# A change to a kernel

A Trainium2 kernel in raw Bass. Each change is traced through the code before it is run; then its result is given, and at the end why.

## The inputs

From the reference program:

~~~python
kernel_name = 'mk_gnn_resnorm_d2_gnn_r8_6564ee'
_drawn_inputs = setup_inputs
def setup_inputs(seed: int=0):
    np.random.seed(seed)
    _w = jnp.asarray
    def _rec_inputs():
        import jax
        import jax.numpy as jnp
        _gk = jax.random.key(seed)
        x = -0.000202 + 1 * jax.random.normal(jax.random.fold_in(_gk, 1), (12500, 256), jnp.float32)
        src = jax.random.randint(jax.random.fold_in(_gk, 2), (200000,), 0, 12500, jnp.int32)
        dst = jax.random.randint(jax.random.fold_in(_gk, 3), (200000,), 0, 12500, jnp.int32)
        _o = jnp.argsort(dst, stable=True)
        src = src[_o]
        dst = dst[_o]
        return (x, src, dst)
    x, src, dst = _rec_inputs()
    def _L0_gnn_setup():
        import jax, jax.numpy as jnp
        import numpy as np
        N_NODES = 3125
        N_EDGES = 50000
        D = 256
        key = jax.random.key(seed)
        k1, k2, k3, k4, k5 = jax.random.split(key, 5)
        feat = jax.random.normal(k1, (N_NODES, D), dtype=jnp.float32)
        src = jax.random.randint(k2, (N_EDGES,), 0, N_NODES, dtype=jnp.int32)
        dst = jax.random.randint(k3, (N_EDGES,), 0, N_NODES, dtype=jnp.int32)
        a = float(np.sqrt(6.0 / (D + D)))
        W1 = jax.random.uniform(k4, (D, D), minval=-a, maxval=a, dtype=jnp.float32)
        W2 = jax.random.uniform(k5, (D, D), minval=-a, maxval=a, dtype=jnp.float32)
        b = jnp.zeros((D,), dtype=jnp.float32)
        return {'feat': feat, 'W1': W1, 'W2': W2, 'b': b, 'src': src, 'dst': dst}
    _L0_gnn_all = _L0_gnn_setup()
    _L0_gnn_in = {k: v for k, v in _L0_gnn_all.items() if k in ('W1', 'W2', 'b')}
    del _L0_gnn_all
    def _L1_gnn_setup():
        import jax, jax.numpy as jnp
        import numpy as np
        N_NODES = 12500
        N_EDGES = 200000
        IN_DIM = 256
        OUT_DIM = 256
        key = jax.random.key(seed)
        k1, k2, k3 = jax.random.split(key, 3)
        x = jax.random.normal(k1, (N_NODES, IN_DIM), dtype=jnp.float32)
        limit = 0.1 * np.sqrt(6.0 / (IN_DIM + OUT_DIM))
        W = jax.random.uniform(k2, (OUT_DIM, IN_DIM), dtype=jnp.float32, minval=-limit, maxval=limit)
        b = jnp.zeros((OUT_DIM,), dtype=jnp.float32)
        edge_index = jax.random.randint(k3, (2, N_EDGES), 0, N_NODES, dtype=jnp.int64)
        return {'x': x, 'W': W, 'b': b, 'edge_index': edge_index}
    _L1_gnn_all = _L1_gnn_setup()
    _L1_gnn_in = {k: v for k, v in _L1_gnn_all.items() if k in ('W', 'b')}
    del _L1_gnn_all
    return {'x': x, 'src': src, 'dst': dst, 'L0_gnn_W1': _L0_gnn_in['W1'], 'L0_gnn_W2': _L0_gnn_in['W2'], 'L0_gnn_b': _L0_gnn_in['b'], 'L1_gnn_W': _L1_gnn_in['W'], 'L1_gnn_b': _L1_gnn_in['b']}
def setup_inputs(seed=0):
    import zlib
    import numpy as np
    out = dict(_drawn_inputs(seed))
    spreads = {'L0_gnn_b': (0.0, 0.8), 'L1_gnn_b': (0.0, 0.1)}
    factors = {'L0_gnn_W2': 3.893}
    for name, (base, spread) in spreads.items():
        noise = np.random.default_rng([zlib.crc32(name.encode()), seed]).standard_normal(out[name].shape)
        drawn = base * np.exp(spread * noise) if base else spread * noise
        out[name] = jnp.asarray(drawn.astype(out[name].dtype))
    for name, factor in factors.items():
        out[name] = (out[name] * factor).astype(out[name].dtype)
    return out
~~~

## The kernel

This version passes the check below. Parts that the changes do not touch are left out, as marked.

~~~python
import concourse.bass as bass
from concourse import mybir
from contextlib import ExitStack
F32, BF16, I32, U8 = mybir.dt.float32, mybir.dt.bfloat16, mybir.dt.int32, mybir.dt.uint8
ALU = mybir.AluOpType
ACT = mybir.ActivationFunctionType
AX = mybir.AxisListType
P = 128
D = 256
KF = D // P
NODES = 12500
EDGES = 200000
NW = -(-NODES // P)
NPAD = NW * P
LAST_ROWS = NODES - (NW - 1) * P
ROUNDS = NW // 2
U = 32
TILES = ROUNDS * U
GT = 8
# ... lines 20 to 23 left out
ACC_W = NW + 1
BLOCKS = -(-TILES // P)
FULL_TILES = EDGES // P
LAST_EDGES = EDGES - FULL_TILES * P
LAST_BLOCK_TILES = TILES - (BLOCKS - 1) * P
# ... lines 29 to 36 left out
GPB = P // GT
LAST_K = 1
# ... lines 39 to 43 left out
ENDS = ROUNDS - 1
AHEAD = 3
HOTS = 4
SUMS = 4
# ... lines 48 to 50 left out
KEPT = 6
KEPT_ROUNDS = ROUNDS - 2
KEPT_TILES = KEPT * KEPT_ROUNDS
UNIT = 3
# ... lines 55 to 65 left out
LATE_BLOCKS = 4
LAST_NODE = (NW - LATE_BLOCKS) * P
# ... lines 68 to 72 left out
HANDS = (ROUNDS - 3) // 2
HAND_U = U - 1
HAND_ROWS = 32
EXTRA_U = HAND_U - 1
EXTRA_ROWS = 16
SPAN = 4
SPANS = (ROUNDS - 1) // SPAN - 1
# ... lines 80 to 82 left out
def gnn(nc, x, src, dst, w1, w2, b0, wl, b1, out):
    table = [nc.dram_tensor("scaled_x", (NPAD, D), F32, kind="Internal").ap(),
# ... lines 85 to 90 left out
    with ExitStack() as ctx:
        def sb(name, shape, dt=F32):
            return ctx.enter_context(nc.sbuf_tensor(name, shape, dt))
# ... lines 94 to 96 left out
        acc = big[:, :].rearrange("p (w f) -> p w f", w=ACC_W)
# ... lines 98 to 136 left out
        bounds = sb("bounds", [P, 2, BLOCKS])
        gmin = sb("gmin", [BLOCKS, GPB])
        gmax = sb("gmax", [BLOCKS, GPB])
        floor_i = sb("floor_i", [BLOCKS, GPB], I32)
        floor_late = sb("floor_late", [BLOCKS, GPB // GR, GR - LAST_K - 1], I32)
        floor_f = sb("floor_f", [BLOCKS, GPB])
# ... lines 143 to 151 stand in the diff
        root = sb("root", [P, NW])
        columns = sb("columns", [P, P])
        hand_rows = [src_lo[:, n * 2 * D:(n + 1) * 2 * D] for n in range(2)]
        hand_src = [columns[0:1, :].bitcast(I32), between[0:1, :].bitcast(I32)]
        extra_rows = src_lo[:, 2 * 2 * D:3 * 2 * D]
        extra_src = [lower[0:1, 0:P // 2].bitcast(I32), ones[0:1, 0:P // 2].bitcast(I32)]
        w1_s = sb("w1_s", [P, KF, D])
        w2_s = sb("w2_s", [P, KF, D])
        pair_counts = [w[:, :, :].rearrange("p k n -> p (k n)").rearrange("p (b n) -> p b n", n=P) for w in (w1_s, w2_s)]
# ... lines 161 to 175 stand in the diff
        out_last = [out_ones[n][:, 0:D] for n in range(2)]
        wl_s = [a_t[n][:, 0, :, :] for n in range(2)]
        e = [sb(f"e{n}", [P, D]) for n in range(2)]
        step_rows = [e[n][:, 0:HI] for n in range(2)]
        scal = sb("scal", [P, 8])
        pair_src = [e[0][:, n * AHEAD_TILES:(n + 1) * AHEAD_TILES] for n in range(LATE_BLOCKS)]
        pair = [scal[:, 2 * n:2 * n + 2] for n in range(4)]
        stats = sb("stats", [P, 2, 6])
        mv = sb("mv", [P, 2, 2])
        banks = ctx.enter_context(nc.psum_tensor("banks", [P, 8, 512], F32))
        def group_sum(buf):
            return banks[:, buf, 0:DW]
# ... lines 188 to 190 left out
        project = [banks[:, 6, s * D:(s + 1) * D] for s in range(2)]
        project_last = [banks[:, SUMS - 1, s * D:(s + 1) * D] for s in range(2)]
# ... lines 193 to 252 left out
        x_in = [sem(f"x_in{n}") for n in range(2)]
# ... lines 254 to 263 left out
        var_ready = sem("var_ready")
# ... lines 265 to 282 left out
        def node_no(layer, m):
            return layer * ROUNDS + m
        def unit_place(n):
# ... lines 286 to 291 stand in the diff
            return layer * HANDS + h
        def act_hand_no(layer, h):
            return layer * FEW + h
        def one_row(layer, start):
            return table[layer].bitcast(U8).rearrange("n (a b) -> a (n b)", a=1)[:, bass.ds(start, ROW_BYTES)]
        @block.sync
        def _(sp):
# ... lines 299 to 302 left out
            sp.dma_start(hand_sources, src[0:(ROUNDS - 1) * U * P].rearrange("(i t) -> i t", t=U * P)[:, EXTRA_U * P:U * P]
                         ).then_inc(sources_in, 16)
            sp.wait_ge(edges_padded, 1)
            for n, edges in enumerate((src, dst)):
                whole = (BLOCKS - 1) * P
                v = nat_i[n].rearrange("p (b e) -> p b e", b=BLOCKS)
                sp.dma_start(v[:, 0:BLOCKS - 1, :],
                             edges[0:whole * P].rearrange("(b p e) -> p b e", p=P, e=P)).then_inc(edges_loaded[n], 16)
                sp.dma_start(v[0:FULL_TILES - whole, BLOCKS - 1, :],
                             edges[whole * P:FULL_TILES * P].rearrange("(p e) -> p e", e=P)).then_inc(edges_loaded[n], 16)
                sp.dma_start(v[FULL_TILES - whole:FULL_TILES - whole + 1, BLOCKS - 1, 0:LAST_EDGES],
                             edges[FULL_TILES * P:EDGES].rearrange("(p e) -> p e", p=1)).then_inc(edges_loaded[n], 16)
            def load_x_chunk(first, end):
                if end * D > NAT_AT:
                    sp.wait_ge(x_padded, 1)
                whole = min(end, NW - 1)
                sp.dma_start(x_all[:, first:whole, :],
                             x[first * P:whole * P, :].rearrange("(w p) f -> p w f", p=P)).then_inc(x_loaded, 16)
                if end == NW:
                    sp.dma_start(x_all[0:LAST_ROWS, NW - 1, :], x[(NW - 1) * P:NODES, :]).then_inc(x_loaded, 16)
# ... lines 323 to 329 left out
            def pass_bases():
                sp.wait_ge(ints_made, 1)
                sp.dma_start(base_dram.rearrange("(b j) -> b j", b=BLOCKS), gmin_i[:, :]).then_inc(ints_stored, 16)
                sp.wait_ge(ints_stored, 16)
                sp.dma_start(base_row[:, :], base_dram.rearrange("(a n) -> a n", a=1)).then_inc(bases_loaded, 16)
            def store_kept(n):
                place, half = unit_place(n), n % (KEPT // UNIT)
# ... lines 337 to 352 left out
                    load_first_places()
            sp.wait_ge(counts_whole, 2)
# ... lines 355 to 368 stand in the diff
                    sp.dma_start(table[1][bass.ds(w * P, P), :], rows[s]).then_inc(stored[s], 16)
                elif isinstance(w, int) and w == NW - 1:
                    sp.dma_start(out[w * P:NODES, :], rows[s][0:LAST_ROWS, :]).then_inc(stored[s], 16)
                else:
                    sp.dma_start(out[bass.ds(w * P, P), :], rows[s]).then_inc(stored[s], 16)
# ... lines 374 to 395 stand in the diff
                for g, w in enumerate((w1_s, w2_s)):
                    sp.dma_start(w[:, :, :].rearrange("p k n -> p (k n)"), pair_dram[:, g * KF * D:(g + 1) * KF * D]
                                 ).then_inc(weights_loaded, 16)
            def layer_end(layer):
                for s in range(2):
                    sp.wait_ge(stored[s], 16 * ((layer + 1) * ROUNDS + 1))
                if layer == 0:
                    sp.sem_inc(table1_whole, 1)
            def sum_rows(layer, s, w):
                sp.dma_start(sums_t[:, s, :], sums_dram[layer][bass.ds(w * P, P), :]).then_inc(sums_in, 16)
# ... lines 406 to 413 left out
            def load_hand_src(layer, h):
                sp.dma_start(hand_src[0], row_bytes[bass.ds(2 * h, 1), 1, :]).then_inc(hand_src_in[0], 16)
# ... lines 416 to 440 left out
            def extra_part(j, part):
# ... lines 442 to 445 left out
                _, starts = nc.values_load_multi_w_load_instructions(
                    extra_src[0][:, first:first + EXTRA_ROWS], engines=[mybir.EngineType.SP], min_val=0,
                    max_val=(NODES - 1) * ROW_BYTES,
                    skip_runtime_bounds_check_because="a source is a node's number, as for the gathers")
                if part == 3 and not (isinstance(j, int) and j == SPANS):
                    load_extra_src(j + 1)
                if part == 0 and not (isinstance(j, int) and j == 1):
# ... lines 453 to 457 left out
            def pass_extra(j):
                sp.wait_ge(extra_in, 16 * P * j)
# ... lines 460 to 466 stand in the diff
                    load_places(i + 2)
                if hand is not None:
# ... lines 469 to 478 stand in the diff
                for c in range(len(X_CHUNKS)):
                    sp.wait_ge(table_stored[c], 16)
                sp.wait_ge(ring_ones, 1)
                sp.wait_ge(ints_stored, 48)
                for layer in range(2):
                    with_kept = layer == 0
                    for s in range(2):
                        load_x(layer, 0, s, s)
                    load_hand_src(layer, 1)
                    if with_kept:
                        load_places(1)
                        load_kept(1)
# ... lines 491 to 533 stand in the diff
                        store(layer, ROUNDS - 1, NW - 2 + s, s, out_last)
                    layer_end(layer)
            with sp.Else():
                sp.wait_ge(acc_zeroed, 1)
                for n in range(2):
                    sp.dma_start(sums_dram[n][0:NPAD, :].rearrange("(p w) f -> p (w f)", p=P),
                                 big[:, 0:NW * DW]).then_inc(sums_zeroed, 16)
                    sp.dma_start(sums_dram[n][NPAD:NPAD + P, :], big[:, NW * DW:ACC_W * DW]).then_inc(sums_zeroed, 16)
                for layer in range(2):
                    sp.wait_ge(tile_over, (layer + 1) * TILES + 1)
                    for s in range(2):
                        load_x(layer, 0, s, s)
# ... lines 546 to 555 stand in the diff
                        store(layer, ROUNDS - 1, NW - 2 + s, s)
                    layer_end(layer)
        @block.gpsimd
        def _(g):
            nc.gpsimd.iota(lane[:, :], pattern=[[0, 1]], base=0, channel_multiplier=1,
                           allow_small_or_imprecise_dtypes=True).then_inc(consts_made, 1)
            nc.gpsimd.iota(floor_i[:, :], pattern=[[2 * P, GPB // GR], [0, GR]], base=-2 * P,
                           channel_multiplier=2 * P * (GPB // GR)).then_inc(consts_made, 1)
            nc.gpsimd.iota(floor_late[:, :, :], pattern=[[2 * P, GPB // GR], [0, GR - LAST_K - 1]], base=0,
                           channel_multiplier=2 * P * (GPB // GR)).then_inc(consts_made, 1)
# ... lines 566 to 584 left out
            def gather_round(layer, i, n, end=U, first=0, ahead=True, whole_at=None, kept_at=None):
                g.wait_ge(idx_ready, layer * ROUNDS + i + 1)
                g.sem_inc(gather_turn, 1)
                for q in range(4):
# ... lines 589 to 591 left out
                    rows = table[layer]
                    if whole_at is not None and q < whole_at:
                        rows = rows[0:LAST_NODE, :]
# ... lines 595 to 603 left out
            def gather_kept(n):
# ... lines 605 to 609 left out
                g.indirect_dma_start(early[place][:, t * D:(t + 1) * D], None, x,
                                     bass.IndirectOffsetOnAxis(ap=sources, axis=0)).then_inc(early_in[place], 16)
# ... lines 612 to 619 left out
            for u in range(KEPT):
                g.indirect_dma_start(ring[:, u, 0:D], None, x,
                                     bass.IndirectOffsetOnAxis(ap=src_col[:, u:u + 1], axis=0)).then_inc(rows_in[u], 16)
# ... lines 623 to 642 left out
            with g.Else():
# ... lines 644 to 651 left out
                for layer in range(2):
                    if layer == 1:
                        g.wait_ge(table1_whole, 1)
                    with g.Fori(0, TILES) as t:
                        g.wait_ge(one_idx_ready, layer * TILES + t + 1)
                        g.sem_inc(gather_turn, 1)
                        g.indirect_dma_start(ring[:, 0, 0:D], None, table[layer],
                                             bass.IndirectOffsetOnAxis(ap=idx[:, 0, 0:1], axis=0)).then_inc(row_in, 16)
# ... lines 660 to 667 left out
        def _(act):
# ... lines 669 to 703 left out
            for c, (first, end) in enumerate(X_CHUNKS):
                if c % 2 == 1:
                    act.wait_ge(table_stored[c], 16)
                    whole = big[:, first * D:end * D].rearrange("p (w f) -> p w f", f=D)
                    last = nc.scalar.copy(whole, zeros[:, :].unsqueeze(2).to_broadcast([P, end - first, D]))
            last.then_inc(acc_zeroed_act, 1)
            def next_idx(layer, i, n):
# ... lines 711 to 714 left out
                nc.scalar.copy(idx[:, idx_buf(layer, n + 1), :],
                               src_col[:, bass.ds(first, U)]).then_inc(idx_ready, 1)
# ... lines 717 to 721 left out
            def take_sums(m, sums):
                act.sem_inc(act_turn, 1)
                nc.scalar.copy(halves[:, :, 0, :], sums[:, :, 0:D]).then_inc(sums_taken, 1)
            def take_turned(layer, m):
                parts = 2 if layer == 0 else 1
                for s in range(2):
                    act.wait_ge(halves_turned, 2 * node_no(layer, m) + s + 1)
                    if s == 0:
                        act.wait_ge(projected, 2 * node_no(layer, m) + 2)
# ... lines 731 to 733 left out
            def norm_root(m):
                act.wait_ge(square_ready, m + 1)
                nc.scalar.activation(pair[2], pair[1], ACT.Sqrt).then_inc(norm_ready, 1)
            def var_root(layer, m):
                act.wait_ge(var_ready, node_no(layer, m) + 1)
                nc.scalar.activation(pair[3], mv[:, :, 1], ACT.Sqrt, bias=epsilon[:, 0:1]).then_inc(var_rooted, 1)
# ... lines 740 to 743 left out
            def load_hand_src(layer, h):
                i = 2 * h + 1 if layer else SPAN * h + 1
                nc.scalar.dma_start(hand_src[1], row_bytes[bass.ds(i, 1), 1, :]).then_inc(hand_src_in[1], 16)
# ... lines 747 to 794 left out
            def round_(layer, i, n, sums, ended, last=False, hand=None, share=0, passed=None, extra=None):
                parts = 2 if layer else 1
                first_row = share * parts * HAND_ROWS
                load_next = (share + 1) * parts == P // HAND_ROWS and not (isinstance(hand, int) and
                                                                         hand == (HANDS if layer else FEW))
                if hand is not None:
                    if share == 0:
                        hand_loaded(layer, hand)
                    starts = load_starts(layer, hand, share * parts, load_next and parts == 1)
                if passed is not None:
                    pass_hand(layer, passed)
                if hand is not None:
                    if share == 0:
                        hand_free(layer, hand)
# ... lines 809 to 820 stand in the diff
                if hand is not None and parts == 2:
                    starts = load_starts(layer, hand, share * parts + 1, load_next)
                    hand_block(layer, first_row, 2, starts)
                if sums:
                    take_turned(layer, i - 1)
                if last and layer == 0:
                    norm_root(i - 1)
                elif last:
                    var_root(layer, i - 1)
                if hand is not None:
                    hand_block(layer, first_row, 3, starts)
                if extra is not None:
                    extra_part(*extra)
# ... lines 834 to 882 left out
            with act.Else():
                for layer in range(2):
                    with act.Fori(0, TILES) as t:
                        act.wait_ge(tile_over, layer * TILES + t + 1)
                        act.sem_inc(act_turn, 1)
                        nc.scalar.copy(idx[:, 0, 0:1], src_col[:, bass.ds(t, 1)]).then_inc(one_idx_ready, 1)
                    with act.Fori(0, ROUNDS) as m:
                        if layer == 1:
                            act.wait_ge(sums_in, 32 * (node_no(layer, m) + 1))
# ... lines 892 to 895 left out
        def _(v):
# ... lines 897 to 932 left out
            nc.vector.memset(x_all[:, NW - 1, :], 0.0).then_inc(x_padded, 1)
# ... lines 934 to 958 left out
            nc.vector.reciprocal(r[:, :], root[:, :]).then_inc(r_made, 1)
# ... lines 960 to 986 left out
            nc.vector.tensor_copy(base_row_f[:, :], block_row[:, :]).then_inc(bases_float, 1)
# ... lines 988 to 1069 left out
            nc.vector.memset(big[:, NW * D:ACC_W * DW], 0.0)
# ... lines 1071 to 1076 left out
                    for g in range(1, AHEAD):
                        group_hot(g * GT, g)
# ... lines 1079 to 1084 stand in the diff
                v.wait_ge(groups_done, group_no(layer, i, k) + 1)
                for n in range(2):
                    here = big[:, bass.ds((block + n) * DW, DW)]
# ... lines 1088 to 1106 stand in the diff
                if layer == 0:
                    v.wait_ge(projected, 2 * m + 4)
                    for s in range(2):
                        nc.vector.scalar_tensor_tensor(e[s][:, :], results[s], mask[:, s:s + 1], b0_s[:, :],
                                                       ALU.mult, ALU.add)
                    ordered()
                    for s in range(2):
                        nc.vector.scalar_tensor_tensor(e[s][:, :], e[s][:, :], 0.01, e[s][:, :], ALU.mult, ALU.max)
                    ordered()
                    for s in range(2):
                        nc.vector.tensor_tensor_reduce(out=rows[s], in0=e[s][:, :], in1=e[s][:, :], scale=1.0,
                                                       scalar=0.0, op0=ALU.mult, op1=ALU.add,
                                                       accum_out=scal[:, 2 + s:3 + s])
                    ordered()
                    v.sem_inc(square_ready, 1)
                else:
                    nc.vector.tensor_scalar(pair[0], sums[:, :, D], 1.0, None, ALU.add)
                    ordered()
                    nc.vector.reciprocal(pair[1], pair[0])
# ... lines 1126 to 1133 stand in the diff
                    v.wait_ge(projected, NW + 2 * m + 4)
                    for s in range(2):
                        nc.vector.scalar_tensor_tensor(rows[s], results[s], scal[:, 2 + s:3 + s], e[s][:, :],
                                                       ALU.mult, ALU.add)
                    ordered()
            def moments(layer, m, xs=x_now, rows=out_now):
                if layer == 0:
# ... lines 1141 to 1150 stand in the diff
                    nc.vector.bn_stats(stats[:, s, :], rows[s])
                ordered()
                for s in range(2):
                    nc.vector.bn_aggr(mv[:, s, :], stats[:, s, :])
                ordered()
                v.sem_inc(var_ready, 1)
            def norm(layer, m, rows=out_now):
                v.wait_ge(var_rooted, node_no(layer, m) + 1)
                nc.vector.reciprocal(pair[3], pair[3])
                ordered()
                for s in range(2):
# ... lines 1162 to 1168 stand in the diff
                    if find and k == FIND_K + 1:
                        find_r(i + 1)
                        ordered()
                        group_hot_scaled(i + 1, (k + AHEAD) % HOTS)
                    elif not last or k == 0:
                        group_hot(first_tile, (k + AHEAD) % HOTS)
                    if find and k == FIND_K:
                        make_places(i + 1)
                    add_group(layer, i, k, block)
                    if k < GR - 1:
# ... lines 1179 to 1195 stand in the diff
            v.wait_ge(flag_made, 1)
            disordered = v.value_load(flag[0:1, 0:1], min_val=0, max_val=1)
            with v.If(disordered == 0):
                v.wait_ge(acc_zeroed_act, 1)
                ordered()
# ... lines 1201 to 1224 stand in the diff
                        group_hot(TILES + 2 * GT, AHEAD_HOTS[2])
            with v.Else():
# ... lines 1227 to 1229 left out
                for layer in range(2):
                    with v.Fori(0, TILES) as t:
                        n = layer * TILES + t
                        v.wait_ge(tile_over, n + 1)
                        nc.vector.tensor_copy(scal[:, 5:6], dst_col[:, bass.ds(t, 1)]).then_inc(dcol_ready, 1)
# ... lines 1235 to 1242 left out
                        nc.vector.tensor_scalar(scal[:, 6:7], scal[:, 6:7], 0.0, None, ALU.is_equal)
                        nc.vector.tensor_tensor(scal[:, 7:8], scal[:, 5:6], dump_row[:, :], ALU.subtract)
                        ordered()
                        nc.vector.scalar_tensor_tensor(scal[:, 7:8], scal[:, 7:8], scal[:, 6:7], dump_row[:, :],
                                                       ALU.mult, ALU.add)
                        ordered()
                        nc.vector.tensor_copy(idx[:, 0, 1:2], scal[:, 7:8])
                        v.wait_ge(combined, n + 1)
                        nc.vector.tensor_copy(ring[:, 1, 0:DW], banks[:, 1, 0:DW])
                        ordered()
                        v.sem_inc(comb_ready, 1)
# ... lines 1254 to 1261 stand in the diff
        def _(pe):
            pe.sem_inc(hot_used, 2)
# ... lines 1264 to 1266 left out
            def turn_edges(n):
                pe.wait_ge(edges_float, n + 1)
                for b in range(BLOCKS):
                    rows = P if b < BLOCKS - 1 else LAST_BLOCK_TILES
                    last = nc.tensor.transpose(banks[:, 4 * n + b // 4, (b % 4) * P:(b % 4) * P + rows],
                                               nat[n][0:rows, b * P:(b + 1) * P], ident[0:rows, 0:rows])
# ... lines 1273 to 1327 left out
            def products(layer, m, results=project):
                weights = (w1_s, w2_s) if layer == 0 else (wt_s,)
                for s in range(2):
                    pe.wait_ge(a_ready[s], node_no(layer, m) + 1)
# ... lines 1332 to 1349 left out
            def add_last_pair(k):
                pe.wait_ge(weights_loaded, 128)
                for b in range(LATE_BLOCKS):
                    rows = LAST_ROWS if b == LATE_BLOCKS - 1 else P
                    results = (out_t, out_ones)[b // 2][b % 2]
                    pe.wait_ge(out_ready[b % 2], ROUNDS - 1 + b // 2)
# ... lines 1356 to 1358 left out
            def round_(layer, i, finish, end=U, with_kept=False, find=False, last_one=False, over=None, h=0, plain=0, spans=None):
                for k in range(GR):
# ... lines 1361 to 1364 left out
                    for u in tiles:
# ... lines 1366 to 1378 left out
                        elif u == EXTRA_U and spans is not None:
                            pe.wait_ge(rows_in[u], 16 * ((SPAN - 1) * spans[0] + ROUNDS + spans[1] + 1))
# ... lines 1381 to 1463 left out
~~~

## The check

Each version is built for the chip and then run in the instruction-level simulator with its race detector on. The run must end, and the outputs must be finite and agree with the reference within bounds. A version can fail by a data race, a semaphore race, a deadlock, NaN or inf, wrong values, a read of memory that it has not written, or a refusal by the build. The simulator fills memory that was never written with NaN and refuses most reads of bytes that still belong to an earlier tile.

## Change 1, to the kernel above

~~~diff
--- before.py
+++ after.py
@@ -143,9 +143,7 @@
         gmin_i = sb("gmin_i", [BLOCKS, GPB], I32)
         bad = sb("bad", [BLOCKS, 4])
         flag = sb("flag", [1, 1], I32)
-        base_row = sb("base_row", [1, BLOCKS * GPB], I32)
         block_row = sb("block_row", [1, BLOCKS * GPB], I32)
-        base_row_f = sb("base_row_f", [1, BLOCKS * GPB])
         here_mask = sb("here_mask", [P, 2, GROUPS])
         r = sb("r", [P, NW])
         r_kept = sb("r_kept", [P, KEPT * (KEPT_ROUNDS + 1)])
@@ -161,15 +159,18 @@
         wt_s = sb("wt_s", [P, KF, D])
         b0_s = sb("b0_s", [P, D])
         b1_s = sb("b1_s", [P, D])
-        x_t = [sb(f"x_t{n}", [P, D]) for n in range(2)]
+        x_space = sb("x_space", [P, 4, D])
+        x_t = [[x_space[:, 2 * n + s, :] for s in range(2)] for n in range(2)]
         a_t = [sb(f"a_t{n}", [P, 2, KF, P]) for n in range(2)]
         out_t = [sb(f"out_t{n}", [P, DW]) for n in range(2)]
         out_now = [out_t[n][:, 0:D] for n in range(2)]
+        base_row = out_t[0][0:1, 0:BLOCKS * GPB].bitcast(I32)
+        base_row_f = out_t[1][0:1, 0:BLOCKS * GPB]
         sums_space = sb("sums_space", [P, KEPT * NW])
         sums_t = sums_space[:, 0:2 * DW].rearrange("p (s f) -> p s f", s=2)
         block_hot = sums_space[:, :].rearrange("p (b t n) -> p b t n", b=2, t=UNIT)
-        hand_sources = x_t[0][0:ROUNDS - 1, 0:2 * P].bitcast(I32)
-        x_now = [x_t[n][:, :] for n in range(2)]
+        hand_sources = x_t[0][0][0:ROUNDS - 1, 0:2 * P].bitcast(I32)
+        x_now = x_t[0]
         x_last = [sums_space[:, n * D:(n + 1) * D] for n in range(2)]
         mask_last = sb("mask_last", [P, 2])
         out_ones = [dst_col[:, n * DW:(n + 1) * DW] for n in range(2)]
@@ -286,6 +287,8 @@
             return (n + PLACE_TURN) % UNITS
         def units_at(place):
             return len(range((place - PLACE_TURN) % UNITS, KEPT_UNITS, UNITS))
+        def x_count(layer, buf, turn):
+            return 32 * (layer * (ROUNDS // 2 + 1 - buf) + turn + 1)
         def idx_buf(layer, i):
             return (layer * ROUNDS + i) % 2
         def hand_no(layer, h):
@@ -355,14 +358,14 @@
             sp.dma_start(pair_dram, pair_made).then_inc(ints_stored, 16)
             sp.wait_ge(ints_made, 2)
             sp.dma_start(row_bytes.rearrange("i n e -> i (n e)"), hand_sources).then_inc(ints_stored, 16)
-            def load_x(layer, m, w, s):
+            def load_x(layer, m, w, s, buf=0):
                 if layer == 1:
                     rows = table[1][bass.ds(w * P, P), :]
-                    sp.dma_start(x_t[s][:, :], rows).then_inc(x_in[s], 16)
+                    sp.dma_start(x_t[buf][s], rows).then_inc(x_in[buf], 16)
                 elif isinstance(w, int) and w == NW - 1:
-                    sp.dma_start(x_t[s][0:LAST_ROWS, :], x[w * P:NODES, :]).then_inc(x_in[s], 16)
+                    sp.dma_start(x_t[buf][s][0:LAST_ROWS, :], x[w * P:NODES, :]).then_inc(x_in[buf], 16)
                 else:
-                    sp.dma_start(x_t[s][:, :], x[bass.ds(w * P, P), :]).then_inc(x_in[s], 16)
+                    sp.dma_start(x_t[buf][s], x[bass.ds(w * P, P), :]).then_inc(x_in[buf], 16)
             def store(layer, m, w, s, rows=out_now):
                 sp.wait_ge(out_ready[s], node_no(layer, m) + 1)
                 if layer == 0:
@@ -374,22 +377,21 @@
             def load_x_last(layer):
                 first = (NW - 2) * P
                 rows = table[1] if layer else x
-                for n in range(2):
-                    sp.wait_ge(x_in[n], 16 * (node_no(layer, ENDS - 1) + 1))
+                sp.wait_ge(x_in[0], x_count(layer, 0, ENDS // 2 - 1))
                 sp.dma_start(x_last[0], rows[first:first + P, :]).then_inc(x_in[0], 16)
-                sp.dma_start(x_last[1][0:LAST_ROWS, :], rows[first + P:NODES, :]).then_inc(x_in[1], 16)
-            def next_x(layer, m):
+                sp.dma_start(x_last[1][0:LAST_ROWS, :], rows[first + P:NODES, :]).then_inc(x_in[0], 16)
+            def next_x(layer, m, buf):
+                if layer or not (isinstance(m, int) and m == 0):
+                    sp.wait_ge(var_ready, node_no(layer, m))
+                for s in range(2):
+                    load_x(layer, m + 1, 2 * m + 2 + s, s, buf)
+            def store_pair(layer, m):
+                for s in range(2):
+                    store(layer, m, 2 * m + s, s)
+            def one_pair(layer, m):
                 sp.wait_ge(var_ready, node_no(layer, m) + 1)
                 for s in range(2):
                     load_x(layer, m + 1, 2 * m + 2 + s, s)
-            def store_pair(layer, m):
-                for s in range(2):
-                    store(layer, m, 2 * m + s, s)
-            def next_pair(layer, m, last=False):
-                if last:
-                    sp.wait_ge(var_ready, node_no(layer, m) + 1)
-                else:
-                    next_x(layer, m)
                 store_pair(layer, m)
             def load_pair_counts():
                 sp.wait_ge(projected, 2 * ROUNDS + 2)
@@ -460,7 +462,8 @@
                 sp.sem_inc(sync_turn, 1)
                 sp.wait_ge(groups_done, group_no(1, SPAN * j + SPAN - 2, GR - 1) + 1)
                 sp.dma_start(ring[:, EXTRA_U, 0:D], extra_rows.bitcast(F32)).then_inc(extra_over, 16)
-            def middle_round(layer, i, kept_ahead=False, places_ahead=False, hand=None, half=0, load_next=False, extra=None):
+            def middle_round(layer, i, kept_ahead=False, places_ahead=False, hand=None, half=0, load_next=False, extra=None,
+                             buf=0):
                 if kept_ahead:
                     load_kept(i + 1)
                 if places_ahead:
@@ -469,10 +472,17 @@
                     if half == 0:
                         hand_free(layer, hand - 1)
                     hand_part(layer, hand, 2 * half)
+                if layer == 0:
+                    next_x(layer, i - 1, buf)
+                if hand is not None:
                     hand_part(layer, hand, 2 * half + 1, load_next)
                 if extra is not None:
                     extra_part(*extra)
-                next_pair(layer, i - 1)
+                if layer == 1:
+                    next_x(layer, i - 1, buf)
+                    store_pair(layer, i - 1)
+                elif not (isinstance(i, int) and i == 1):
+                    store_pair(layer, i - 2)
             sp.wait_ge(flag_made, 1)
             disordered = sp.value_load(flag[0:1, 0:1], min_val=0, max_val=1)
             with sp.If(disordered == 0):
@@ -491,43 +501,45 @@
                         load_places(2)
                     hand_part(layer, 1, 0)
                     hand_part(layer, 1, 1)
-                    middle_round(layer, 1, with_kept, with_kept, 1, 1, True)
+                    middle_round(layer, 1, with_kept, with_kept, 1, 1, True, buf=1)
                     pass_hand(layer, 1)
                     if layer == 0:
                         with sp.Fori(1, HANDS - 1) as h:
                             middle_round(layer, 2 * h, True, True, h + 1, 0)
-                            middle_round(layer, 2 * h + 1, True, True, h + 1, 1, True)
+                            middle_round(layer, 2 * h + 1, True, True, h + 1, 1, True, buf=1)
                             pass_hand(layer, h + 1)
                         middle_round(layer, 2 * HANDS - 2, True, True, HANDS, 0)
-                        middle_round(layer, 2 * HANDS - 1, True, True, HANDS, 1)
+                        middle_round(layer, 2 * HANDS - 1, True, True, HANDS, 1, buf=1)
                         pass_hand(layer, HANDS)
                         middle_round(layer, 2 * HANDS, True)
-                        middle_round(layer, KEPT_ROUNDS)
+                        middle_round(layer, KEPT_ROUNDS, buf=1)
                     else:
                         load_extra_src(1)
                         middle_round(layer, 2, hand=2, half=0)
-                        middle_round(layer, 3, hand=2, half=1, load_next=True, extra=(1, 0))
+                        middle_round(layer, 3, hand=2, half=1, load_next=True, extra=(1, 0), buf=1)
                         pass_hand(layer, 2)
                         with sp.Fori(1, SPANS) as g:
                             middle_round(layer, SPAN * g, hand=2 * g + 1, half=0, extra=(g, 1))
-                            middle_round(layer, SPAN * g + 1, hand=2 * g + 1, half=1, load_next=True, extra=(g, 2))
+                            middle_round(layer, SPAN * g + 1, hand=2 * g + 1, half=1, load_next=True, extra=(g, 2), buf=1)
                             pass_hand(layer, 2 * g + 1)
                             middle_round(layer, SPAN * g + 2, hand=2 * g + 2, half=0, extra=(g, 3))
                             pass_extra(g)
-                            middle_round(layer, SPAN * g + 3, hand=2 * g + 2, half=1, load_next=True, extra=(g + 1, 0))
+                            middle_round(layer, SPAN * g + 3, hand=2 * g + 2, half=1, load_next=True, extra=(g + 1, 0), buf=1)
                             pass_hand(layer, 2 * g + 2)
                         middle_round(layer, SPAN * SPANS, hand=HANDS, half=0, extra=(SPANS, 1))
-                        middle_round(layer, SPAN * SPANS + 1, hand=HANDS, half=1, extra=(SPANS, 2))
+                        middle_round(layer, SPAN * SPANS + 1, hand=HANDS, half=1, extra=(SPANS, 2), buf=1)
                         pass_hand(layer, HANDS)
                         middle_round(layer, SPAN * SPANS + 2, extra=(SPANS, 3))
                         pass_extra(SPANS)
-                        middle_round(layer, SPAN * SPANS + 3)
+                        middle_round(layer, SPAN * SPANS + 3, buf=1)
+                    if layer == 0:
+                        store_pair(layer, ENDS - 2)
                     load_x_last(layer)
                     if layer == 0:
                         for s in range(2):
                             sp.wait_ge(stored[s], 16 * (ROUNDS - 1))
                         sp.sem_inc(table1_whole, 1)
-                    next_pair(layer, ROUNDS - 2, last=True)
+                    store_pair(layer, ENDS - 1)
                     if layer == 0:
                         load_pair_counts()
                     for s in range(2):
@@ -546,10 +558,10 @@
                     for s in range(2):
                         sum_rows(layer, s, s)
                     with sp.Fori(0, ROUNDS - 2) as m:
-                        next_pair(layer, m)
+                        one_pair(layer, m)
                         for s in range(2):
                             sum_rows(layer, s, 2 * m + 2 + s)
-                    next_pair(layer, ROUNDS - 2)
+                    one_pair(layer, ROUNDS - 2)
                     for s in range(2):
                         sum_rows(layer, s, NW - 2 + s)
                     for s in range(2):
@@ -809,12 +821,16 @@
                     hand_block(layer, first_row, 0, starts)
                 if not (last and layer):
                     next_idx(layer, i, n)
-                if ended:
+                if ended and (layer or last):
                     roots(layer, i - 2)
+                elif ended:
+                    norm_root(i - 2)
                 if hand is not None and parts == 2:
                     hand_block(layer, first_row, 1, starts)
                 if sums and layer == 0 and not last:
                     clear_sums(i - 1)
+                    if ended:
+                        var_root(layer, i - 2)
                 if sums and layer == 1:
                     act.wait_ge(groups_added, group_no(layer, i, LAST_K + 1) + SUMS)
                     take_sums(i - 1, acc[:, bass.ds(2 * i - 2, 2), :])
@@ -1079,6 +1095,8 @@
             for place in range(UNITS):
                 v.wait_ge(kept_out[place], 16 * units_at(place))
             nc.vector.memset(ring[:, :, D:DW], 1.0).then_inc(ring_ones, 1)
+            def x_arrived(layer, buf, turn):
+                return x_in[buf], x_count(layer, buf, turn)
             def load_block(i, k):
                 return v.value_load(block_row[0:1, bass.ds(i * GR + k, 1)], min_val=0, max_val=NW - 1)
             def add_group(layer, i, k, block):
@@ -1088,19 +1106,19 @@
                     last = nc.vector.scalar_tensor_tensor(here, group_sum(k % SUMS), here_mask[:, n, bass.ds(i * GR + k, 1)],
                                                           here, ALU.mult, ALU.add)
                 last.then_inc(groups_added, 1)
-            def mix(m, sums, xs=x_now, mask=pair[0], last=False):
+            def mix(m, sums, arrived, xs=x_now, mask=pair[0], last=False):
                 two = bass.ds(2 * m, 2)
                 nc.vector.scalar_tensor_tensor(mask, sums[:, :, D], 0.0, r[:, two], ALU.is_gt, ALU.mult)
                 if last:
                     v.wait_ge(halves_turned, 2 * m)
+                v.wait_ge(*arrived)
                 for s in range(2):
-                    v.wait_ge(x_in[s], 16 * (m + 1))
                     nc.vector.scalar_tensor_tensor(halves[:, s, 0, :], xs[s], root[:, bass.ds(2 * m + s, 1)],
                                                    sums[:, s, 0:D], ALU.mult, ALU.add)
                     nc.vector.tensor_tensor(halves[:, s, 1, :], xs[s], sums[:, s, 0:D],
                                             ALU.mult).then_inc(mixed, 1)
                 ordered()
-            def finish_sums(layer, m, sums, xs=x_now, mask=scal, results=project, rows=out_now):
+            def finish_sums(layer, m, sums, arrived, xs=x_now, mask=scal, results=project, rows=out_now):
                 if rows is out_now:
                     for s in range(2):
                         v.wait_ge(stored[s], 16 * (node_no(layer, m) + 1))
@@ -1126,8 +1144,8 @@
                     ordered()
                     nc.vector.tensor_tensor(pair[2], pair[1], sums[:, :, D], ALU.mult)
                     ordered()
+                    v.wait_ge(*arrived)
                     for s in range(2):
-                        v.wait_ge(x_in[s], 16 * (node_no(1, m) + 1))
                         nc.vector.scalar_tensor_tensor(e[s][:, :], b1_s[:, :], scal[:, 4 + s:5 + s], xs[s],
                                                        ALU.mult, ALU.add)
                     ordered()
@@ -1141,10 +1159,10 @@
                     v.wait_ge(norm_ready, m + 1)
                     nc.vector.tensor_scalar(pair[2], pair[2], 1e-12, None, ALU.max)
                     ordered()
-                    nc.vector.reciprocal(pair[0], pair[2])
+                    nc.vector.reciprocal(pair[1], pair[2])
                     ordered()
                     for s in range(2):
-                        nc.vector.scalar_tensor_tensor(rows[s], e[s][:, :], scal[:, s:s + 1], xs[s],
+                        nc.vector.scalar_tensor_tensor(rows[s], e[s][:, :], scal[:, 2 + s:3 + s], xs[s],
                                                        ALU.mult, ALU.add)
                     ordered()
                 for s in range(2):
@@ -1162,7 +1180,8 @@
                     nc.vector.tensor_scalar(rows[s], rows[s], mv[:, s, 0:1], scal[:, 6 + s:7 + s],
                                             ALU.subtract, ALU.mult).then_inc(out_ready[s], 1)
                 ordered()
-            def round_(layer, i, sums, ended, find=False, last=False):
+            def round_(layer, i, buf, turn, sums, ended, find=False, last=False):
+                whole = layer or last
                 block = load_block(i, 0)
                 for k in range(GR):
                     first_tile = i * U + (k + AHEAD) * GT
@@ -1179,17 +1198,22 @@
                         block = load_block(i, k + 1)
                     ordered()
                     if ended and k == 0:
-                        finish_sums(layer, i - 2, acc[:, bass.ds(2 * i - 4, 2), :])
-                        moments(layer, i - 2)
-                    if ended and k == LAST_K and not last:
+                        finish_sums(layer, i - 2, acc[:, bass.ds(2 * i - 4, 2), :], x_arrived(layer, buf, turn - 1), x_t[buf])
+                        if whole:
+                            moments(layer, i - 2, x_t[buf])
+                    if ended and k == LAST_K and layer == 1 and not last:
                         norm(layer, i - 2)
                     if sums and k == LAST_K and layer == 0:
-                        mix(i - 1, acc[:, bass.ds(2 * i - 2, 2), :])
+                        mix(i - 1, acc[:, bass.ds(2 * i - 2, 2), :], x_arrived(0, 1 - buf, turn - 1 + buf), x_t[1 - buf])
+                        if ended and not last:
+                            moments(layer, i - 2, x_t[buf])
+                    if ended and k == LAST_K + 1 and not whole:
+                        norm(layer, i - 2)
                     if last and k == LAST_K:
                         norm(layer, i - 2)
-                        finish_sums(layer, i - 1, acc[:, NW - 4:NW - 2, :])
+                        finish_sums(layer, i - 1, acc[:, NW - 4:NW - 2, :], x_arrived(layer, 1, turn - 1), x_t[1])
                         if layer == 1:
-                            moments(layer, i - 1)
+                            moments(layer, i - 1, x_t[1 - buf])
                             norm(layer, i - 1)
             v.wait_ge(w_copied, 1)
             v.wait_ge(weights_loaded, 96)
@@ -1201,24 +1225,26 @@
                 for layer in range(2):
                     if layer == 1:
                         v.wait_ge(acc_zeroed, ROUNDS)
-                    round_(layer, 0, False, False, layer == 0)
+                    round_(layer, 0, 0, 0, False, False, layer == 0)
                     if layer == 0:
                         hide_last_pair()
-                    round_(layer, 1, True, False, layer == 0)
-                    with v.Fori(2, KEPT_ROUNDS) as i:
-                        round_(layer, i, True, True, layer == 0)
-                    round_(layer, KEPT_ROUNDS, True, True)
-                    round_(layer, ROUNDS - 1, True, True, last=True)
+                    round_(layer, 1, 1, 0, True, False, layer == 0)
+                    with v.Fori(1, KEPT_ROUNDS // 2) as h:
+                        for n in range(2):
+                            round_(layer, 2 * h + n, n, h, True, True, layer == 0)
+                    round_(layer, KEPT_ROUNDS - 1, 0, KEPT_ROUNDS // 2, True, True, layer == 0)
+                    round_(layer, KEPT_ROUNDS, 1, KEPT_ROUNDS // 2, True, True)
+                    round_(layer, ROUNDS - 1, 0, ENDS // 2, True, True, last=True)
                     if layer == 0:
-                        mix(ENDS, acc[:, NW - 2:NW, :], x_last, mask_last[:, :], last=True)
-                        moments(layer, ENDS - 1)
+                        mix(ENDS, acc[:, NW - 2:NW, :], x_arrived(0, 0, ENDS // 2), x_last, mask_last[:, :], last=True)
+                        moments(layer, ENDS - 1, x_t[1])
                         norm(layer, ENDS - 1)
                         for n in range(2):
                             nc.vector.memset(out_ones[n][:, D:DW], 1.0)
                             nc.vector.memset(out_t[n][:, D:DW], 1.0)
                         group_hot(TILES, AHEAD_HOTS[0])
                         group_hot(TILES + GT, AHEAD_HOTS[1])
-                    finish_sums(layer, ENDS, acc[:, NW - 2:NW, :], x_last, mask_last, project_last, out_last)
+                    finish_sums(layer, ENDS, acc[:, NW - 2:NW, :], x_arrived(layer, 0, ENDS // 2), x_last, mask_last, project_last, out_last)
                     moments(layer, ENDS, x_last, out_last)
                     norm(layer, ENDS, out_last)
                     if layer == 0:
@@ -1254,8 +1280,8 @@
                     with v.Fori(0, ROUNDS) as m:
                         v.wait_ge(sums_in, 32 * (node_no(layer, m) + 1))
                         if layer == 0:
-                            mix(m, sums_t)
-                        finish_sums(layer, m, sums_t)
+                            mix(m, sums_t, arrived=(x_in[0], 32 * (node_no(layer, m) + 1)))
+                        finish_sums(layer, m, sums_t, arrived=(x_in[0], 32 * (node_no(layer, m) + 1)))
                         moments(layer, m)
                         norm(layer, m)
         @block.tensor
~~~

### Trace

Step 1. The hunks, in order.
- Allocations: `base_row` and `base_row_f` become views of `out_t[0]` and `out_t[1]`. `x_t` becomes two pair buffers inside `x_space` [P, 4, D].
- `x_count` is new. `load_x` gains `buf` and increments `x_in[buf]` for both halves.
- `load_x_last` counts on `x_in[0]` alone. `next_x` waits on one fewer `var_ready`. `store_pair`, `one_pair` and `middle_round` are rearranged, and layer 0 stores pair i-2 instead of i-1.
- SP call sites receive `buf=1` on odd rounds, plus `store_pair(layer, ENDS - 2)` and `store_pair(layer, ENDS - 1)`.
- Act: in layer 0 `var_root(i-2)` moves behind `clear_sums(i-1)`.
- Vector: `mix` and `finish_sums` take `arrived`. `moments` writes `pair[1]` instead of `pair[0]`. Layer 0 runs `moments(i-2)` after `mix(i-1)` and `norm(i-2)` at `LAST_K + 1`. The loop covers two rounds per trip.
- The Else path uses `x_in[0]` with 32 per pair.

Step 2. Constants: NW = 98, ROUNDS = 49, ENDS = 48, KEPT_ROUNDS = 47, BLOCKS = 13, GPB = 16, GR = 4 (U / GT), HANDS = 23, SPANS = 11. `BLOCKS * GPB` is 208, below D = 256, so the views fit `out_t`. Growth is 4096 - 2048 - 2·832 = 384 bytes per partition. The total cannot be formed from the printed lines.

Step 3. Do the aliased bases collide with output rows? The DMA into `base_row` and the copy into `base_row_f` belong to setup. The first printed write of `out_t` is `tensor_tensor_reduce(out=rows[s]` in `finish_sums(0)`, in Vector round 2. By then `block_row` is being read by `value_load` and `here_mask` by `add_group`, so the products of the bases exist. The reads of `base_row_f` are in left-out lines, and any setup use of `out_t` is unseen too. Nothing printed conflicts. The bitcast is 4 bytes to 4 bytes, the same form as `hand_sources`.

Step 4. Do the `x_in` counts match? `middle_round(i)` loads pair i into buffer i % 2. Buffer 0 receives pairs 0, 2, ..., 46, which is 24; the last pair 48 goes to `x_last` but also counts on `x_in[0]`, which makes 25 per layer. Buffer 1 receives 1, ..., 47, which is 24. The offset `ROUNDS // 2 + 1 - buf` gives 25 and 24, so both agree. Every wait is for a whole multiple of 32, so both DMAs of a pair have landed; the Trainium skill's DMA page says that only the full increment means the data has landed.

Could a later pair's increments meet an earlier wait? Pair i+2 is issued only after `var_ready` reaches i+1, hence after Vector has passed its wait for pair i. For the last pair SP itself waits for `x_count(layer, 0, 23)` first. The counts are sound.

Step 5. Vector indices. Fori h = 1..22 covers rounds 2..45; then come 46 (buf 0, turn 23), 47 (buf 1, turn 23) and 48 (buf 0, turn 24).
- Round 1: `mix(0)` uses `x_arrived(0, 0, 0)`, which is 32. Right.
- Round 2: `finish_sums(0)` uses buf 0, turn 0. `mix(1)` uses buf 1, turn 0. Right.
- Round 25: pair 23 is buf 1, turn 11, with turn = 12. `mix(24)` uses buf 0, turn 12 - 1 + 1 = 12. Right.
- Round 48: pair 46 is buf 0, turn 23. Pair 47 is buf 1, turn 23, and its moments use `x_t[1]`. The final pair uses count 32·25 on `x_last`. Right.

Step 6. Is a pair buffer overwritten while it is read? The load of pair i replaces pair i-2 and waits for `var_ready` ≥ layer·49 + i-1, which `moments(i-2)` posts after Vector's reads of `xs` for that pair. For i = 1 in layer 0 there is no wait, and buffer 1 is fresh: `hand_sources` lies in `x_t[0][0]`, and the pair-0 load still follows `sp.wait_ge(ints_stored, 48)`. In layer 1, i = 1 waits for 49, meaning all of layer 0. Pair 0 of layer 1 follows `layer_end`. Each reuse has its wait.

Step 7. Does the delayed `moments(i-2)` lose its mask or norm? `finish_sums(i-2)` reads `scal[:, 0:2]` at k = 0, before `mix(i-1)` rewrites it at k = 1. The sum of squares is in `scal[:, 2:4]`. Act reads it and writes `pair[2]` before `norm_ready`. `moments` waits for `norm_ready`, puts the reciprocal in `pair[1]`, and then reads `scal[:, 2 + s:3 + s]`. The new mask for i-1 survives, which the old `pair[0]` target would have destroyed. The next accumulation into columns 2:4 is a round later on the same engine, behind `ordered()`.

Step 8. What can touch `e`, `scal` or `out_now` between k = 0 and the moments at k = 1? The calls `find_r(i + 1)`, `make_places`, `group_hot` and `group_hot_scaled` may fall there. Their bodies are left out, and `step_rows` is a view of `e`, with no printed use. If one of them used it, values would be wrong. This stays the open risk; no printed line shows it.

Step 9. Act against Vector in round i, layer 0. Act runs `norm_root(i-2)` after `square_ready` from k = 0, then `clear_sums(i-1)`, which can wait for `mixed`, then `var_root(i-2)`. Vector runs `mix(i-1)`, then `moments(i-2)` with `norm_ready` already given, then `norm(i-2)` at k = 2 behind `var_rooted`. `mix` does not wait for `var_rooted`, so this is no cycle. In round 1, `ended` is false on both sides. In round 48 Act runs `roots(46)` whole and Vector runs moments at k = 0 through `whole`, so they match.

Step 10. SP progress. In layer 0, `middle_round(i)` needs moments i-2 and then `out_ready` i-1 for `store_pair(i-2)`; both arise in Vector round i. Vector round i+1 needs store i-2 and, at k = 1, pair i. The earlier calls in the same `middle_round`, `load_kept(i + 1)` and `load_places(i + 2)`, feed round i+1 and `make_places(i + 2)`, which comes before `finish_sums(i-1)` if FIND_K is 0. Their waits therefore cannot lie later than that. `pass_hand(h + 1)`, taken as serving round 2h + 2 from `bass.ds(2 * h, 1)`, comes after store 2h - 1, which Vector produces in round 2h + 1. No cycle.

Do those loads now run too early, since SP is about a round ahead? In the prologue and `middle_round(1)` the same functions were called with no `var_ready` wait in front, which suggests that they carry their own waits; the bodies are left out.

Step 11. End of layer 0. `middle_round(47)` stores pair 45, then `store_pair(46)` waits for `out_ready` 47, from `norm(46)` in round 48. Only then does `load_x_last` write `sums_space`, as late as before. `stored` ≥ 16·48 is one initial 16 plus 47 stores (0..46), and all are issued. `store_pair(47)` waits for `norm(47)`, which follows `mix(ENDS)`, fed by the already issued `load_x_last`. Layer 1 stores pair i-1 in round i, as before, with the last in `store_pair(layer, ENDS - 1)`. Both layers issue 49 stores, as `layer_end` expects.

Step 12. The Else path: every pair adds 32 to `x_in[0]`, and the waits ask for 32·(node + 1). `one_pair` loads after the moments of m. Sound.

Step 13. Weighing: counts, buffer turns and scalar columns close on printed lines; the queue orders close as far as the printed lines show. The riskiest new access is the delayed read of `xs` and `scal` in `moments(i-2)`; `sp.wait_ge(var_ready, node_no(layer, m))` and the move to `pair[1]` close it. What remains is unseen: helper use of `e`, other uses of `out_t`, the waits inside helpers such as `load_kept` and `load_places`, and 384 bytes of space. The forecast is a pass, and wrong values or a data race would be the likeliest failure.

Verdict before the run: it passes the check (chance of passing: 77 in 100).

### Result

The version passed the check. It also gave the right result on a Trainium2 chip.

## Why change 1 passed

A near version failed with a semaphore race:

~~~text
SemaphoreRace: SP (I-2136) increments semaphore 227:x_in0 from 800 to 816 and is not ordered after DVE (I-14158)'s wait for it >= 800, which can be met by SP (I-1741) (incremented it to 800) and also by this update: on hardware the wait may pass after either.
~~~

From that version to this one (the hunks that bear on the fault; 9 others are left out):

~~~diff
--- before.py
+++ after.py
@@ -288,4 +288,6 @@
         def units_at(place):
             return len(range((place - PLACE_TURN) % UNITS, KEPT_UNITS, UNITS))
+        def x_count(layer, buf, turn):
+            return 32 * (layer * (ROUNDS // 2 + 1 - buf) + turn + 1)
         def idx_buf(layer, i):
             return (layer * ROUNDS + i) % 2
@@ -360,9 +362,9 @@
                 if layer == 1:
                     rows = table[1][bass.ds(w * P, P), :]
-                    sp.dma_start(x_t[buf][s], rows).then_inc(x_in[s], 16)
+                    sp.dma_start(x_t[buf][s], rows).then_inc(x_in[buf], 16)
                 elif isinstance(w, int) and w == NW - 1:
-                    sp.dma_start(x_t[buf][s][0:LAST_ROWS, :], x[w * P:NODES, :]).then_inc(x_in[s], 16)
+                    sp.dma_start(x_t[buf][s][0:LAST_ROWS, :], x[w * P:NODES, :]).then_inc(x_in[buf], 16)
                 else:
-                    sp.dma_start(x_t[buf][s], x[bass.ds(w * P, P), :]).then_inc(x_in[s], 16)
+                    sp.dma_start(x_t[buf][s], x[bass.ds(w * P, P), :]).then_inc(x_in[buf], 16)
             def store(layer, m, w, s, rows=out_now):
                 sp.wait_ge(out_ready[s], node_no(layer, m) + 1)
@@ -1095,4 +1096,6 @@
                 v.wait_ge(kept_out[place], 16 * units_at(place))
             nc.vector.memset(ring[:, :, D:DW], 1.0).then_inc(ring_ones, 1)
+            def x_arrived(layer, buf, turn):
+                return x_in[buf], x_count(layer, buf, turn)
             def load_block(i, k):
                 return v.value_load(block_row[0:1, bass.ds(i * GR + k, 1)], min_val=0, max_val=NW - 1)
@@ -1142,6 +1145,6 @@
                     nc.vector.tensor_tensor(pair[2], pair[1], sums[:, :, D], ALU.mult)
                     ordered()
+                    v.wait_ge(*arrived)
                     for s in range(2):
-                        v.wait_ge(x_in[s], 16 * (node_no(1, m) + 1))
                         nc.vector.scalar_tensor_tensor(e[s][:, :], b1_s[:, :], scal[:, 4 + s:5 + s], xs[s],
                                                        ALU.mult, ALU.add)
@@ -1196,5 +1199,5 @@
                     ordered()
                     if ended and k == 0:
-                        finish_sums(layer, i - 2, acc[:, bass.ds(2 * i - 4, 2), :], x_t[buf])
+                        finish_sums(layer, i - 2, acc[:, bass.ds(2 * i - 4, 2), :], x_arrived(layer, buf, turn - 1), x_t[buf])
                         if whole:
                             moments(layer, i - 2, x_t[buf])
~~~

SP now loads a pair earlier: `sp.wait_ge(var_ready, node_no(layer, m))` lets pair i of layer 1 go out before Vector has passed its wait for pair i-1 (in layer 0, from pair 2 on, `mix(i-1)` passes its wait before `moments(i-2)` posts `var_ready`). That is safe only because consecutive pairs count on different semaphores: `sp.dma_start(x_t[buf][s], rows).then_inc(x_in[buf], 16)`.

The near version kept `x_in[s]`, one stream for both buffers. Its 800 equals 16 · (49 + 1), so the wait is likely the one in `finish_sums` for layer 1, pair 0. SP I-2136, which takes the count to 816, is then likely half 0 of pair 1. That load needs only `var_ready` ≥ 49, already reached when layer 0 ended, so nothing puts it after DVE I-14158's wait, nor after the increment by SP I-1741 that this wait counts.

Now pair 1 adds to `x_in[1]`. The next increments of `x_in[0]` come from pair 2, behind `var_ready` ≥ 50. `moments(1, 0)` posts that after Vector has passed its wait. `x_count` puts the wait at 32 · (25 + 0 + 1) = 832, both halves whole.

The message names one order that would have made the increment safe, after the wait; an order after the increments that the wait counted would also have done. The Trainium skill's DMA page gives the chip's reason: with two DMAs in flight on one semaphore, the later one's early engine completions can fill the count, so one semaphore per in-flight slot. The near version's stale read on a chip: not run.

The trace in hindsight. Step 4 decided it: it recounted `x_in` per buffer (25 and 24 pairs a layer, waits in multiples of 32) and asked whether a later pair's increments could meet an earlier wait, closing that with `var_ready`. This is the near version's fault. Step 5's turns recount correctly.

Step 13 named the delayed `moments(i-2)` as riskiest; the near run broke at the counts instead.

Steps 3, 8 and 10 rested on left-out lines: other uses of `out_t`, the helpers' use of `e`, and the waits inside `load_kept` and `load_places`. Step 2 could not total the space. The check's pass settles these for the simulator and the build, and the chip run gave the right result.

When a change lets a second load start before the consumer has passed its wait for the first alone, check that the next increment of the semaphore that this wait counts is ordered after the wait, or after the increments which that wait counts; a semaphore for each buffer in flight, as here, keeps the second load's increments off it.
